# A change to a kernel

A Trainium2 kernel in raw Bass. Each change is traced through the code before it is run; then its result is given, and at the end why.

## The inputs

From the reference program:

~~~python
kernel_name = 'mk_cond_seq_d2_seqx_r8_99d3f7'
~~~

The reference program's inputs, by name, type and shape:

~~~text
x: float32 [8, 256, 128]
itok_B_34_63: int32 [8]
fside_Bx16xSxS_0: float32 [8, 16, 256, 256]
itok_B_0_15: int32 [8]
mask_Bx1xSxS_bk0: bool [8, 1, 256, 256]
L0_cond_W_ada: float32 [128, 256]
L0_cond_b_ada: float32 [256]
L0_cond_Wq: float32 [128, 128]
L0_cond_bq: float32 [128]
L0_cond_Wk: float32 [128, 128]
L0_cond_bk: float32 [128]
L0_cond_Wv: float32 [128, 128]
L0_cond_bv: float32 [128]
L0_cond_Wo: float32 [128, 128]
L0_cond_bo: float32 [128]
L0_cond_W1: float32 [128, 512]
L0_cond_b1: float32 [512]
L0_cond_W2: float32 [512, 128]
L0_cond_b2: float32 [128]
L0_cond_g2: float32 [128]
L0_cond_beta2: float32 [128]
L1_cond_down_W: float32 [32, 128]
L1_cond_down_b: float32 [32]
L1_cond_up_W: float32 [128, 32]
L1_cond_up_b: float32 [128]
L1_cond_expert_W: float32 [16, 32, 32]
L1_cond_expert_b: float32 [16, 32]
L1_cond_domain_emb: float32 [16, 32]
L1_cond_ln_gamma: float32 [128]
L1_cond_ln_beta: float32 [128]
~~~

## The kernel

This version passes the check below. Parts that the changes do not touch are left out, as marked.

~~~python
import concourse.bass as bass
from concourse import mybir
from contextlib import ExitStack
def cond_seq_kernel(nc, x, tstep, fside, domain, mask, wts, cols, rows, bo, down, up, expert,
                    identf, identb, out):
    fp32 = mybir.dt.float32
    bf16 = mybir.dt.bfloat16
    i32 = mybir.dt.int32
    u8 = mybir.dt.uint8
    ALU = mybir.AluOpType
    ACT = mybir.ActivationFunctionType
    B, S, D = x.shape
    H = fside.shape[1]
    HD = D // H
    P = 128
    QT = S // P
    FF = 4
    A = down.shape[1]
    NE = 16
    G = 4
    NG = H // G
    QS = float(HD) ** -0.5
    EPS = 1e-5
    MASKED = -3.0e38
    RING = 8
    NPT = 8
    NPARTS = 3
    KROWS = NPARTS * NPARTS * HD
    LAG = 4
# ... lines 30 to 32 left out
    RESCALE, STEPS_T = 4000.0, 100.0
    ROUND = 12582912.0
    ROUNDS = 3
    MAGIC = float(0x5F3759DF)
    parts_dram = nc.dram_tensor("parts_dram", [2, 2, NPARTS, HD, H, S], bf16).ap()
    ctx = ExitStack()
    with ctx:
        def sb(name, shape, dt=fp32):
            return ctx.enter_context(nc.sbuf_tensor(name, shape, dt))
        def sem(name):
            return ctx.enter_context(nc.semaphore(name))
        wts_sb = sb("wts_sb", [P, wts.shape[1]])
        WQ, WK, WV, WO = (wts_sb[:, i * D:(i + 1) * D] for i in range(4))
        WADA = wts_sb[:, 4 * D:6 * D]
# ... lines 47 to 51 left out
        def col(i, n=1, p=P):
            return cols_sb[0:p, i:i + n]
        rows_sb = sb("rows_sb", [P, 3, D])
# ... lines 55 to 71 left out
        vaug = sb("vaug", [P, 2, QT, H, 32])
        mask_sb = sb("mask_sb", [P, 2, QT, S], u8)
        maskb = sb("maskb", [P, 2, QT, S], bf16)
        F = sb("F", [P, RING, G, QT, S])
        mx = sb("mx", [P, 2, QT, H])
        nanfix = sb("nanfix", [P, 2, QT, H])
        PT = sb("PT", [P, NPT, QT, S])
# ... lines 79 to 100 left out
        qbias = sb("qbias", [P, 1])
        wsel = sb("wsel", [A, B, A])
        bsel = sb("bsel", [A, B])
        st3 = sb("st3", [P, B * QT, 6])
        mv3 = sb("mv3", [P, B * QT, 2])
        nt3 = sb("nt3", [P, 4, B * QT])
        y = x_sb
        banks = [ctx.enter_context(nc.psum_tensor(f"bank{i}", [P, 512], fp32)) for i in range(8)]
        SB = banks[0:2]
        ZB = banks[2:4]
        CB = banks[4]
        MA, MB, MC = banks[5:8]
        GROUPS = [(i, i + 1) for i in range(0, B - 2, 2)] + [(B - 2,), (B - 1,)]
        EB = ZB[0]
        UB = [SB[0], SB[1], ZB[1], CB, MB]
        names = """w_in w2_in w2_halved cols_in rows_in bo_in down_in up_in expert_in idf_in idb_in
            t_in dom_in ones_set pads_set stack_pads_set
            emb_x emb_sin emb_exp emb_silu ada_mm ada_ready dom_ready wsel_mm wsel_ready
            stats1 y1_seed nt1_step z1_ready t1_done x1T_ready qkp_done qk_ready rest_ready part2_ready parts_ready
            vp_done v_ready maskb_ready scores_done scores_read even_centered odd_centered
            nan_ready turned probs_ready ctx_done ctxA_ready tc_done rsum_fixed rsum_inv
            ctxn_ready tc2_done ctxT_ready o_done x2_ready stats2 y2_seed nt2_step z2_ready
            t2_done hT_ready ff1_done u_ready th_ready g_ready ff2_done x3_ready dn_done hid_ready
            ghid_ready eo_done eo_ready up_done st3_step y3_seed nt3_step y_step y_ready
            out_done""".split()
        sm = {n: sem(n) for n in names}
        x_in = [sem(f"x_in{i}") for i in range(B)]
        mask_in = [sem(f"mask_in{i}") for i in range(2)]
        f_in = [sem(f"f_in{i}") for i in range(RING)]
        q_in = [sem(f"q_in{i}") for i in range(2)]
        k_in = [sem(f"k_in{i}") for i in range(2)]
        parts_out = [sem(f"parts_out{i}") for i in range(2)]
        block = ctx.enter_context(nc.Block())
        STEPS = range(-1, B + 2)
        def item(n, back):
            return n - back if 0 <= n - back < B else None
        def turning(n, h):
            s = H * n + h - LAG
            return (s // H, s % H) if 0 <= s < B * H else None
        def using(n, h):
            s = H * n + h - LAG - (G - 1) - 2
            return (s // H, s % H // G) if 0 <= s < B * H and s % G == 0 else None
        def newton_seed(dve, mv, nt, stats_sem, seed_sem, v0, s0, n):
            dve.wait_ge(stats_sem, v0)
            nc.vector.tensor_scalar(nt[:, 2, :], mv, EPS, None, ALU.add).then_inc(seed_sem, 1)
            dve.wait_ge(seed_sem, s0 + 1)
            nc.vector.tensor_scalar(nt[:, 0, :], nt[:, 2, :], -0.5, None, ALU.mult).then_inc(seed_sem, 1)
            nc.vector.tensor_scalar(nt[:, 3, :].bitcast(i32), nt[:, 2, :].bitcast(i32), 1, None,
                                    ALU.logical_shift_right).then_inc(seed_sem, 1)
            dve.wait_ge(seed_sem, s0 + 3)
            nc.vector.tensor_scalar(nt[:, 1, :].bitcast(i32), nt[:, 3, :].bitcast(i32), -1.0, MAGIC,
                                    ALU.mult, ALU.add).then_inc(seed_sem, 1)
        def newton_round(dve, nt, step_sem, k):
            if k:
                dve.wait_ge(step_sem, 3 * k)
            nc.vector.tensor_tensor(out=nt[:, 2, :], in0=nt[:, 1, :], in1=nt[:, 1, :],
                                    op=ALU.mult).then_inc(step_sem, 1)
            dve.wait_ge(step_sem, 3 * k + 1)
            nc.vector.tensor_tensor(out=nt[:, 3, :], in0=nt[:, 2, :], in1=nt[:, 0, :],
                                    op=ALU.mult).then_inc(step_sem, 1)
            dve.wait_ge(step_sem, 3 * k + 2)
            nc.vector.scalar_tensor_tensor(nt[:, 1, :], nt[:, 3, :], 1.5, nt[:, 1, :],
                                           ALU.add, ALU.mult).then_inc(step_sem, 1)
        def newton_steps(dve, nt, seed_sem, s0, step_sem, k0):
            dve.wait_ge(seed_sem, s0)
            for r in range(ROUNDS):
                newton_round(dve, nt, step_sem, k0 + r)
        NSTEP = 3 * ROUNDS
        NSEED = 4
        @block.sync
        def _(sp):
            def load_x(b):
                sp.dma_start(x_sb[:, b, :, :], x[b].rearrange("(t p) d -> p t d", p=P)).then_inc(x_in[b], 16)
            def load_mask(b):
                if b >= 2:
                    sp.wait_ge(sm["maskb_ready"], b - 1)
                sp.dma_start(mask_sb[:, b % 2, :, :],
                             mask[b, 0].rearrange("(t p) k -> p t k", p=P)).then_inc(mask_in[b % 2], 16)
            def load_bias(b, g):
                r = (b * NG + g) % RING
                if b >= 2:
                    sp.wait_ge(sm["turned"], H * (b - 2) + G * (g + 1))
                sp.dma_start(F[:, r, :, :, :],
                             fside[b, G * g:G * (g + 1)].rearrange("h (t p) k -> p h t k", p=P)
                             ).then_inc(f_in[r], 16)
# ... lines 186 to 196 left out
            sp.dma_start(rows_sb[:, :, :], rows.rearrange("(o r) d -> o r d", o=1).to_broadcast([P, 3, D])
                         ).then_inc(sm["rows_in"], 16)
            sp.dma_start(dom_i[:, :], domain.rearrange("(o b) -> o b", o=1).to_broadcast([A + 1, B])
                         ).then_inc(sm["dom_in"], 16)
            sp.dma_start(expert_sb, expert).then_inc(sm["expert_in"], 16)
            for b in range(B):
                if b >= 1:
                    load_mask(b)
                    load_bias(b, 0)
                else:
                    sp.wait_ge(sm["stack_pads_set"], 1)
                for w in range(2):
                    sp.wait_ge(sm["parts_ready"], 2 * b + w + 1)
                    sp.dma_start(parts_dram[b % 2, w].rearrange("i d h s -> (d h) i s"),
                                 parts[:, w, :, :]).then_inc(parts_out[w], 16)
                if b >= 2:
                    sp.wait_ge(sm["scores_done"], H * (b - 1))
                pq = parts_dram[b % 2, 0].rearrange("i d h s -> (i d) (h s)")
                pk = parts_dram[b % 2, 1].rearrange("j d h s -> j d (h s)")
                sp.wait_ge(parts_out[0], 16 * (b + 1))
                sp.dma_start(qstack[0:KROWS, b % 2, :, :].rearrange("p h s -> p (h s)"),
                             pq.unsqueeze(0).to_broadcast([NPARTS, NPARTS * HD, H * S])
                             ).then_inc(q_in[b % 2], 16)
                sp.wait_ge(parts_out[1], 16 * (b + 1))
                for j in range(NPARTS):
                    sp.dma_start(kstack[j * NPARTS * HD:(j + 1) * NPARTS * HD, b % 2, :, :]
# ... lines 223 to 226 left out
                    load_bias(b, g)
                if b == 0:
                    sp.dma_start(wts_sb[:, 6 * D:], wts[:, 6 * D:]).then_inc(sm["w2_in"], 16)
                    sp.dma_start(bo_sb[:, :], bo).then_inc(sm["bo_in"], 16)
                    sp.dma_start(down_sb[:, :], down).then_inc(sm["down_in"], 16)
                    sp.dma_start(up_sb[:, :], up).then_inc(sm["up_in"], 16)
            for b in range(B):
                sp.wait_ge(sm["y_ready"], QT * (b + 1))
                sp.dma_start(out[b].rearrange("(t p) d -> p t d", p=P), y[:, b, :, :]).then_inc(sm["out_done"], 16)
            sp.wait_ge(sm["out_done"], 16 * B)
        @block.gpsimd
        def _(pool):
            pool.memset(ones_row[:, :], 1.0).then_inc(sm["pads_set"], 1)
            pool.wait_ge(sm["pads_set"], 1)
            for st in (qstack, kstack):
                last = pool.memset(st[64:P, :, :, :].rearrange("p n h s -> p (n h s)").bitcast(i32), 0)
            last.then_inc(sm["stack_pads_set"], 1)
            pool.wait_ge(sm["stack_pads_set"], 1)
            def center(n, h):
                r = (n * NG + h // G) % RING
                pool.wait_ge(sm["scores_read"], H * n + h + 1)
                z = F[:, r, h % G, :, :]
                pool.tensor_tensor(out=z, in0=z, in1=mx[:, n % 2, :, h:h + 1].to_broadcast([P, QT, S]),
                                   op=ALU.subtract).then_inc(sm["odd_centered"], 1)
            def nan_fix(n):
                if n >= 2:
                    pool.wait_ge(sm["rsum_fixed"], n - 1)
                pool.tensor_scalar(nanfix[:, n % 2, :, :], mx[:, n % 2, :, :], 2.0, 0.0,
                                   ALU.mult, ALU.mult).then_inc(sm["nan_ready"], 1)
            def qk_rest_out(b):
                pool.wait_ge(sm["qk_ready"], 4 * (b + 1))
                if b >= 1:
                    pool.wait_ge(sm["part2_ready"], b + 1)
                pool.tensor_tensor(out=qk_rest[:, :, :], in0=qkf[:, :, :], in1=parts[:, :, 0, :],
                                   op=ALU.subtract).then_inc(sm["rest_ready"], 1)
            def qk_part3(b, w):
                pool.wait_ge(sm["part2_ready"], b + 2)
                pool.tensor_tensor(out=parts[:, w, 2, :], in0=qk_rest[:, w, :], in1=parts[:, w, 1, :],
                                   op=ALU.subtract).then_inc(sm["parts_ready"], 1)
            def eo_ones(n):
                pool.wait_ge(sm["ctx_done"], NG * B)
                pool.wait_ge(sm["nan_ready"], B)
                pool.memset(eoT[A:A + 1, :, :], 1.0).then_inc(sm["pads_set"], 1)
                pool.wait_ge(sm["pads_set"], 2)
            table = {5: [(qk_rest_out, -1)], 7: [(lambda b: qk_part3(b, 0), -1)],
                     8: [(lambda b: qk_part3(b, 1), -1)], 15: [(nan_fix, 0)]}
            for n in STEPS:
                for h in range(H):
                    c = item(n, 0)
                    if c is not None and h % 2 == 1:
                        center(c, h)
                    for f, back in table.get(h, []):
                        c = item(n, back)
                        if c is not None and not (f is not nan_fix and c == 0):
                            f(c)
                if n == B:
                    eo_ones(n)
        @block.scalar
        def _(act):
            act.wait_ge(sm["emb_x"], 6)
            nc.scalar.activation(emb[:, 3, :], emb[:, 2, :], ACT.Sin).then_inc(sm["emb_sin"], 1)
            act.wait_ge(sm["emb_sin"], 1)
            nc.scalar.activation(emb[:, 4, :], emb[:, 3, :], ACT.Exp, scale=-1.0).then_inc(sm["emb_exp"], 1)
            act.wait_ge(sm["cols_in"], 16)
            nc.scalar.activation(qbias[:, :], col(BQ), ACT.Copy, scale=QS)
            def x1T_out(b):
                act.wait_ge(sm["t1_done"], b + 1)
                act.wait_ge(sm["ada_ready"], 2)
                nc.scalar.activation(x1T[:, b, :], MA[:, 0:S], ACT.Identity, bias=ada[:, 1, b:b + 1],
                                     scale=ada[:, 0, b:b + 1]).then_inc(sm["x1T_ready"], 1)
            def mask_bias(b):
                act.wait_ge(mask_in[b % 2], 16 * (b // 2 + 1))
                if b >= 2:
                    act.wait_ge(sm["scores_done"], H * (b - 1))
                nc.scalar.activation(maskb[:, b % 2, :, :], mask_sb[:, b % 2, :, :], ACT.Copy,
                                     scale=MASKED).then_inc(sm["maskb_ready"], 1)
            def qk_out(b):
                act.wait_ge(sm["qkp_done"], b + 1)
                if b >= 1:
                    act.wait_ge(sm["rest_ready"], b + 1)
                    for w in range(2):
                        act.wait_ge(parts_out[w], 16 * b)
                for w, bias, scale in ((0, qbias[:, :], QS), (1, col(BK), 1.0)):
                    for dst in (qkf[:, w, :], parts[:, w, 0, :]):
                        nc.scalar.activation(dst, MA[:, w * S:(w + 1) * S], ACT.Identity, bias=bias, scale=scale
                                             ).then_inc(sm["qk_ready"], 1)
            def probs(c, h):
                k = H * c + h
                act.wait_ge(sm["turned"], k + 1)
                if k == 0:
                    act.wait_ge(sm["wsel_mm"], 1)
                if k >= NPT:
                    act.wait_ge(sm["ctx_done"], (k - NPT) // G + 1)
                nc.scalar.activation(PT[:, k % NPT, :, :], ZB[k % 2][:, :].rearrange("p (t q) -> p t q", t=QT),
                                     ACT.Exp).then_inc(sm["probs_ready"], 1)
            def ctxA_out(c, j):
                act.wait_ge(sm["ctx_done"], NG * c + 2 * (j + 1))
                if c >= 1:
                    act.wait_ge(sm["tc_done"], 2 * c)
                nc.scalar.activation(ctxA[:, 2 * j:2 * j + 2, :],
                                     CB[:, :].rearrange("p (g q) -> p g q", g=2), ACT.Copy
                                     ).then_inc(sm["ctxA_ready"], 1)
            def ctxT_out(c):
                act.wait_ge(sm["tc2_done"], c + 1)
                if c >= 1:
                    act.wait_ge(sm["o_done"], c)
                nc.scalar.activation(ctxT[:, :], MB[:, 0:S], ACT.Copy).then_inc(sm["ctxT_ready"], 1)
            def x2_out(c):
                act.wait_ge(sm["o_done"], c + 1)
                if c >= 2:
                    act.wait_ge(sm["ff2_done"], c - 1)
                nc.scalar.activation(x2[:, c % 2, :, :], MC[:, 0:S].rearrange("p (t d) -> p t d", t=QT),
                                     ACT.Copy).then_inc(sm["x2_ready"], 1)
            def hT_out(c):
                act.wait_ge(sm["t2_done"], c + 1)
                if c >= 1:
                    act.wait_ge(sm["ff1_done"], 2 * c)
                nc.scalar.activation(hT[:, :], MB[:, S:2 * S], ACT.Identity, bias=col(BETA2), scale=col(G2)
                                     ).then_inc(sm["hT_ready"], 1)
            def th_out(c, j):
                act.wait_ge(sm["u_ready"], 2 * c + j + 1)
                if c >= 1:
                    act.wait_ge(sm["g_ready"], 2 * (c - 1) + j + 1)
                nc.scalar.activation(th[:, 2 * j:2 * j + 2, :], u[:, 2 * j:2 * j + 2, :], ACT.Tanh,
                                     scale=0.851).then_inc(sm["th_ready"], 1)
            def x3_out(c):
                act.wait_ge(sm["ff2_done"], c + 1)
                nc.scalar.activation(x3T[:, c, :], MA[:, 0:S], ACT.Identity, bias=col(B2)
                                     ).then_inc(sm["x3_ready"], 1)
            def hid_out(c):
                act.wait_ge(sm["dn_done"], c + 1)
                nc.scalar.activation(hid[:, c, :], MA[0:A, S:2 * S], ACT.Identity, bias=col(DOWNB, 1, A)
                                     ).then_inc(sm["hid_ready"], 1)
            def gelu(j):
                for b in GROUPS[j]:
                    act.wait_ge(sm["hid_ready"], b + 1)
                    nc.scalar.activation(ghid[:, b, :], hid[:, b, :], ACT.Gelu).then_inc(sm["ghid_ready"], 1)
            def eo_out(j):
                act.wait_ge(sm["eo_done"], j + 1)
                act.wait_ge(sm["ctx_done"], NG * B)
                for b in GROUPS[j]:
                    nc.scalar.activation(eoT[0:A, b, :], EB[0:A, (b % 2) * S:(b % 2 + 1) * S], ACT.Identity,
                                         bias=bsel[:, b:b + 1]).then_inc(sm["eo_ready"], 1)
            table = {0: [(x1T_out, -1)], 2: [(hT_out, 2), (qk_out, -1)],
                     6: [(lambda c: th_out(c, 0), 2)], 7: [(lambda c: th_out(c, 1), 2)],
                     9: [(mask_bias, -1)], 10: [(ctxT_out, 1), (x3_out, 2)],
                     12: [(x2_out, 1), (hid_out, 2)]}
            tail = {(B, 4): [(gelu, 0)], (B, 6): [(gelu, 1), (eo_out, 0)], (B, 8): [(gelu, 2)],
                    (B, 11): [(eo_out, 1)], (B, 12): [(eo_out, 2)],
                    (B, 14): [(gelu, 3), (eo_out, 3)], (B + 1, 13): [(gelu, 4), (eo_out, 4)]}
            for n in STEPS:
                for h in range(H):
                    t = turning(n, h)
                    if t is not None:
                        probs(*t)
                    w = using(n, h)
                    if w is not None and w[1] % 2 == 1:
                        ctxA_out(w[0], w[1] // 2)
                    for f, back in table.get(h, []):
                        c = item(n, back)
                        if c is not None:
                            f(c)
                    for f, j in tail.get((n, h), []):
                        f(j)
        @block.vector
        def _(dve):
            def stats1(t0, t1):
                for t in range(t0, t1):
                    if t % QT == 0:
                        dve.wait_ge(x_in[t // QT], 16)
                    nc.vector.bn_stats(st1[:, t, :], x_sb[:, t // QT, t % QT, :]).then_inc(sm["stats1"], 1)
                for t in range(t0, t1):
                    dve.wait_ge(sm["stats1"], t0 + t + 1)
                    nc.vector.bn_aggr(mv1[:, t, :], st1[:, t, :]).then_inc(sm["stats1"], 1)
            dve.wait_ge(sm["t_in"], 16)
            dve.wait_ge(sm["cols_in"], 16)
# ... lines 403 to 411 left out
            def link(ins, s="emb_silu"):
                chain[0] += 1
                ins.then_inc(sm[s], 1)
                dve.wait_ge(sm[s], chain[0])
# ... lines 416 to 421 left out
            nc.vector.tensor_scalar(emb[:, 1, :], col(PHASE).to_broadcast([P, B]), 6.283185307179586, None,
                                    ALU.mult).then_inc(sm["emb_x"], 1)
            dve.wait_ge(sm["emb_x"], 4)
            nc.vector.tensor_tensor(out=emb[:, 5, :], in0=emb[:, 0, :], in1=emb[:, 1, :], op=ALU.add
# ... lines 426 to 429 left out
            def norm1(b):
                if b >= 2:
                    dve.wait_ge(sm["t1_done"], b - 1)
                dve.wait_ge(sm["nt1_step"], NSTEP * (1 if b == 0 else 2))
                for t in range(QT):
                    k = b * QT + t
                    last = nc.vector.tensor_scalar(z1[:, b % 2, t, :], x_sb[:, b, t, :], mv1[:, k, 0:1],
                                                   nt1[:, 1, k:k + 1], ALU.subtract, ALU.mult)
                last.then_inc(sm["z1_ready"], 1)
# ... lines 439 to 467 left out
            def dlink(ins):
                dchain[0] += 1
                ins.then_inc(sm["dom_ready"], 1)
                dve.wait_ge(sm["dom_ready"], dchain[0])
# ... lines 472 to 477 left out
            dlink(nc.vector.tensor_scalar(dom[A:E1, 4, :], dom[A:E1, 2, :], -1.0, 1.0, ALU.mult, ALU.add))
            assert dchain[0] == 6
            stats1(QT, B * QT)
            newton_seed(dve, mv1[:, QT:, 1], nt1[:, :, QT:], sm["stats1"], sm["y1_seed"],
                        2 * B * QT, NSEED, (B - 1) * QT)
            newton_steps(dve, nt1[:, :, QT:], sm["y1_seed"], 2 * NSEED, sm["nt1_step"], ROUNDS)
            nc.vector.memset(vaug[:, :, :, :, :], 0.0).then_inc(sm["ones_set"], 1)
            dve.wait_ge(sm["ones_set"], 1)
            nc.vector.memset(vaug[:, :, :, :, HD:HD + 1], 1.0).then_inc(sm["ones_set"], 1)
            dve.wait_ge(sm["wsel_mm"], 1)
            nc.vector.tensor_copy(wsel[:, :, :].rearrange("a b o -> a o b"),
                                  MC[0:A, 0:A * B].rearrange("a (o b) -> a o b", b=B)
                                  ).then_inc(sm["wsel_ready"], 1)
            nc.vector.tensor_copy(bsel[:, :], MC[0:A, A * B:A * B + B]).then_inc(sm["wsel_ready"], 1)
            def scores(n, h):
                r = (n * NG + h // G) % RING
                dve.wait_ge(sm["scores_done"], H * n + h + 1)
                if h % G == 0:
                    dve.wait_ge(f_in[r], 16 * ((n * NG + h // G) // RING + 1))
                if h == 0 and n >= 2:
                    dve.wait_ge(sm["nan_ready"], n - 1)
                for t in range(QT):
                    last = nc.vector.tensor_tensor_reduce(
                        out=F[:, r, h % G, t, :], in0=SB[h % 2][:, t * S:(t + 1) * S], in1=F[:, r, h % G, t, :],
                        scale=1.0, scalar=-3.4e38, op0=ALU.add, op1=ALU.max,
                        accum_out=mx[:, n % 2, t, h:h + 1])
                last.then_inc(sm["scores_read"], 1)
            def center(n, h):
                r = (n * NG + h // G) % RING
                dve.wait_ge(sm["scores_read"], H * n + h + 1)
                for t in range(QT):
                    z = F[:, r, h % G, t, :]
                    last = nc.vector.tensor_scalar(z, z, mx[:, n % 2, t, h:h + 1], None, ALU.subtract)
                last.then_inc(sm["even_centered"], 1)
            def v_out(b):
                dve.wait_ge(sm["vp_done"], b + 1)
                dve.wait_ge(sm["rows_in"], 16)
                dve.wait_ge(sm["ones_set"], 2)
                if b >= 2:
                    dve.wait_ge(sm["ctx_done"], NG * (b - 1))
# ... lines 518 to 522 left out
                last.then_inc(sm["v_ready"], 1)
            def norm_ctx(c):
                dve.wait_ge(sm["tc_done"], 2 * (c + 1))
                dve.wait_ge(sm["nan_ready"], c + 1)
# ... lines 527 to 541 left out
            def stats2(c):
# ... lines 543 to 545 left out
                for t in range(QT):
                    nc.vector.bn_stats(st2[:, t, :], x2[:, c % 2, t, :]).then_inc(sm["stats2"], 1)
                for t in range(QT):
                    dve.wait_ge(sm["stats2"], 2 * QT * c + QT + t)
                    nc.vector.bn_aggr(mv2[:, c % 2, t, :], st2[:, t, :]).then_inc(sm["stats2"], 1)
                newton_seed(dve, mv2[:, c % 2, :, 1], nt2, sm["stats2"], sm["y2_seed"], 2 * QT * (c + 1),
                            NSEED * c, QT)
            def round2(c, r):
                if r == 0:
                    dve.wait_ge(sm["y2_seed"], NSEED * (c + 1))
                newton_round(dve, nt2, sm["nt2_step"], ROUNDS * c + r)
            def norm2(c):
                dve.wait_ge(sm["nt2_step"], NSTEP * (c + 1))
                if c >= 1:
                    dve.wait_ge(sm["t2_done"], c)
                for t in range(QT):
                    last = nc.vector.tensor_scalar(z2[:, t, :], x2[:, c % 2, t, :], mv2[:, c % 2, t, 0:1],
                                                   nt2[:, 1, t:t + 1], ALU.subtract, ALU.mult)
                last.then_inc(sm["z2_ready"], 1)
            def u_out(c, j):
                dve.wait_ge(sm["ff1_done"], 2 * c + j + 1)
                if c >= 1:
                    dve.wait_ge(sm["ff2_done"], c)
                nc.vector.tensor_tensor(out=u[:, 2 * j:2 * j + 2, :],
                                        in0=(MB, MC)[j][:, :].rearrange("p (f s) -> p f s", f=2),
                                        in1=col(B1 + 2 * j, 2).unsqueeze(2).to_broadcast([P, 2, S]),
                                        op=ALU.add).then_inc(sm["u_ready"], 1)
            def halve_w2(n):
                dve.wait_ge(sm["w2_in"], 16)
                nc.vector.tensor_scalar(W2, W2, 0.5, None, ALU.mult).then_inc(sm["w2_halved"], 1)
            def g_out(c, j):
                dve.wait_ge(sm["th_ready"], 2 * c + j + 1)
                uu = u[:, 2 * j:2 * j + 2, :]
                nc.vector.scalar_tensor_tensor(uu, th[:, 2 * j:2 * j + 2, :], 1.0, uu, ALU.add, ALU.mult
                                               ).then_inc(sm["g_ready"], 1)
            def qk_part2(b):
                dve.wait_ge(sm["rest_ready"], b + 2)
                nc.vector.tensor_copy(parts[:, :, 1, :], qk_rest[:, :, :]).then_inc(sm["part2_ready"], 1)
            def norm3(q):
                dve.wait_ge(sm["up_done"], q + 1)
                if q == 0:
                    dve.wait_ge(sm["rows_in"], 16)
                k0 = QT * GROUPS[q][0]
                tiles = range(k0, k0 + QT * len(GROUPS[q]))
                nt = nt3[:, :, k0:tiles.stop]
                def bank(i):
                    return UB[q][:, (i % (2 * QT)) * D:(i % (2 * QT) + 1) * D]
                for i in tiles:
                    nc.vector.bn_stats(st3[:, i, :], bank(i)).then_inc(sm["st3_step"], 1)
                for i in tiles:
                    dve.wait_ge(sm["st3_step"], k0 + i + 1)
                    nc.vector.bn_aggr(mv3[:, i, :], st3[:, i, :]).then_inc(sm["st3_step"], 1)
                newton_seed(dve, mv3[:, k0:tiles.stop, 1], nt, sm["st3_step"], sm["y3_seed"], 2 * tiles.stop,
                            NSEED * q, len(tiles))
                for i in tiles:
                    nc.vector.scalar_tensor_tensor(y[:, i // QT, i % QT, :], bank(i), mv3[:, i, 0:1],
                                                   rows_sb[:, 1, :], ALU.subtract, ALU.mult
                                                   ).then_inc(sm["y_step"], 1)
                newton_steps(dve, nt, sm["y3_seed"], NSEED * (q + 1), sm["nt3_step"], ROUNDS * q)
                dve.wait_ge(sm["nt3_step"], NSTEP * (q + 1))
                for i in tiles:
                    dve.wait_ge(sm["y_step"], i + 1)
                    yt = y[:, i // QT, i % QT, :]
                    nc.vector.scalar_tensor_tensor(yt, yt, nt3[:, 1, i:i + 1], rows_sb[:, 2, :],
                                                   ALU.mult, ALU.add).then_inc(sm["y_ready"], 1)
            table = {0: [(norm2, 2)], 4: [(lambda c: u_out(c, 0), 2)],
                     5: [(lambda c: u_out(c, 1), 2), (qk_part2, -1)],
                     6: [(v_out, 0)], 7: [(lambda c: g_out(c, 0), 2)], 8: [(lambda c: g_out(c, 1), 2)],
                     9: [(norm_ctx, 1)], 12: [(stats2, 1), (norm1, -2)], 13: [(lambda c: round2(c, 0), 1)],
                     14: [(lambda c: round2(c, 1), 1)], 15: [(lambda c: round2(c, 2), 1)]}
            tail = {(0, 15): [(halve_w2, 0)], (B, 10): [(norm3, 0)], (B + 1, 1): [(norm3, 1)],
                    (B + 1, 6): [(norm3, 2)], (B + 1, 9): [(norm3, 3)], (B + 1, 13): [(norm3, 4)]}
            for n in STEPS:
                for h in range(H):
                    c = item(n, 0)
                    if c is not None:
                        scores(c, h)
                        if h % 2 == 1:
                            center(c, h - 1)
                    for f, back in table.get(h, []):
                        c = item(n, back)
                        if c is not None and not (f is qk_part2 and c == 0):
                            f(c)
                    for f, j in tail.get((n, h), []):
                        f(j)
        @block.tensor
        def _(pe):
            mm = nc.tensor.matmul
            def turn(dst, src, start=True, stop=True):
                return mm(dst, src, idf[:, :], start=start, stop=stop, is_transpose=True)
            def turn_z1(b):
# ... lines 637 to 646 left out
            def project_qk(b):
                pe.wait_ge(sm["x1T_ready"], b + 1)
                mm(MA[:, 0:S], WQ, x1T[:, b, :], start=True, stop=True)
                mm(MA[:, S:2 * S], WK, x1T[:, b, :], start=True, stop=True).then_inc(sm["qkp_done"], 1)
            def project_v(b):
                pe.wait_ge(sm["qk_ready"], 4 * min(b + 2, B))
                for t in range(QT):
                    last = mm(MA[:, t * D:(t + 1) * D], x1T[:, b, t * P:(t + 1) * P], WV, start=True, stop=True)
                last.then_inc(sm["vp_done"], 1)
# ... lines 656 to 683 left out
            def context(c, g):
                pe.wait_ge(sm["probs_ready"], H * c + G * (g + 1))
                if g == 0:
                    pe.wait_ge(sm["v_ready"], c + 1)
                if g % 2 == 0 and NG * c + g >= 2:
                    pe.wait_ge(sm["ctxA_ready"], (NG * c + g) // 2)
                for kt in range(QT):
                    for j in range(G):
                        h = G * g + j
                        last = mm(CB[32 * j:32 * j + 32, (g % 2) * S:(g % 2 + 1) * S],
                                  vaug[:, c % 2, kt, h, :], PT[:, (H * c + h) % NPT, kt, :],
                                  start=(kt == 0), stop=(kt == QT - 1))
                last.then_inc(sm["ctx_done"], 1)
# ... lines 697 to 706 left out
            def turn_ctxn(c):
                pe.wait_ge(sm["ctxn_ready"], c + 1)
                for t in range(QT):
                    last = turn(MB[:, t * P:(t + 1) * P], ctxn[:, t, :])
                last.then_inc(sm["tc2_done"], 1)
# ... lines 712 to 722 left out
            def turn_z2(c):
                pe.wait_ge(sm["z2_ready"], c + 1)
                for t in range(QT):
                    last = turn(MB[:, S + t * P:S + (t + 1) * P], z2[:, t, :])
                last.then_inc(sm["t2_done"], 1)
            def ff1(c, j):
                if j == 0:
                    pe.wait_ge(sm["hT_ready"], c + 1)
                else:
                    pe.wait_ge(sm["x2_ready"], c + 1)
                for i in range(2):
                    f = 2 * j + i
                    last = mm((MB, MC)[j][:, i * S:(i + 1) * S], W1[:, f * P:(f + 1) * P], hT[:, :],
                              start=True, stop=True)
                last.then_inc(sm["ff1_done"], 1)
# ... lines 738 to 747 left out
            def down_project(c):
                pe.wait_ge(sm["x3_ready"], c + 1)
                if c == 0:
                    pe.wait_ge(sm["down_in"], 16)
                mm(MA[0:A, S:2 * S], down_sb[:, :], x3T[:, c, :], start=True, stop=True).then_inc(sm["dn_done"], 1)
# ... lines 753 to 765 left out
            mm(MC[0:A, A * B:A * B + B], expert_sb[:, A * A + A:A * A + 2 * A], dom[:, 3, :],
               start=False, stop=True).then_inc(sm["wsel_mm"], 1)
            def expert(j):
                if j == 0:
                    pe.wait_ge(sm["probs_ready"], H * B)
                else:
                    pe.wait_ge(sm["eo_ready"], GROUPS[j][0])
                for b in GROUPS[j]:
                    pe.wait_ge(sm["ghid_ready"], b + 1)
                    last = mm(EB[0:A, (b % 2) * S:(b % 2 + 1) * S], wsel[:, b, :], ghid[:, b, :],
                              start=True, stop=True)
                last.then_inc(sm["eo_done"], 1)
            def up_project(j):
                if j == 0:
                    pe.wait_ge(sm["up_in"], 16)
# ... lines 781 to 788 left out
                for b in GROUPS[j]:
                    pe.wait_ge(sm["eo_ready"], b + 1)
                    for t in range(QT):
                        o = UB[j][:, (b % 2 * QT + t) * D:(b % 2 * QT + t + 1) * D]
                        mm(o, eoT[:, b, t * P:(t + 1) * P], up_sb[:, :], start=True, stop=False)
                        last = turn(o, x3T[:, b, t * P:(t + 1) * P], start=False, stop=True)
                last.then_inc(sm["up_done"], 1)
            table = {0: [(turn_z1, -1)], 2: [(turn_z2, 2), (project_qk, -1)], 4: [(lambda c: ff1(c, 0), 2)],
                     5: [(project_v, 0), (lambda c: ff1(c, 1), 2)], 8: [(turn_ctx, 1)], 10: [(turn_ctxn, 1), (ff2, 2)],
                     12: [(out_project, 1), (down_project, 2)]}
            tail = {(B, 6): [(expert, 0)], (B, 9): [(up_project, 0), (expert, 1)],
                    (B, 11): [(up_project, 1), (expert, 2)], (B, 12): [(up_project, 2)],
                    (B, 14): [(expert, 3), (up_project, 3)], (B + 1, 13): [(expert, 4), (up_project, 4)]}
            for n in STEPS:
                for h in range(H):
                    c = item(n, 0)
                    if c is not None:
                        score(c, h)
                    t = turning(n, h)
                    if t is not None:
                        turn_scores(*t)
                    w = using(n, h)
                    if w is not None:
                        context(*w)
                    for f, back in table.get(h, []):
                        c = item(n, back)
                        if c is not None and not (f in (turn_z1, project_qk) and c == 0):
                            f(c)
                    for f, j in tail.get((n, h), []):
                        f(j)
def kernel(**inputs):
    import math
    import ml_dtypes
    import numpy as np
    import concourse.bacc as bacc
    from concourse import mybir
    from concourse.bass_utils import run_bass_kernel_spmd
    a = {k: np.asarray(v) for k, v in inputs.items()}
    f32 = np.float32
    B, S, D = a["x"].shape
    H = a["fside_Bx16xSxS_0"].shape[1]
    A = a["L1_cond_down_W"].shape[0]
    NE = a["L1_cond_expert_W"].shape[0]
    P, half = 128, D // 2
    freqs = np.exp(np.arange(half, dtype=f32) * f32(-math.log(10000.0) / (half - 1))).astype(f32)
    freq = np.concatenate([freqs, freqs])
    phase = np.concatenate([np.zeros(half, f32), np.full(half, 0.25, f32)])
    ecol = np.full(P, -1.0, f32)
    ecol[:NE] = np.arange(NE)
    L0 = lambda n: a["L0_cond_" + n]
    L1 = lambda n: a["L1_cond_" + n]
    w2 = L0("W2").reshape(4, P, D).transpose(1, 0, 2).reshape(P, 4 * D)
    by_dim = lambda v: v.reshape(*v.shape[:-1], H, D // H).swapaxes(-1, -2).reshape(v.shape)
    wts = np.concatenate([by_dim(L0("Wq")), by_dim(L0("Wk")), L0("Wv"), L0("Wo"), L0("W_ada"), L0("W1"), w2], axis=1)
    downb = np.zeros(P, f32)
    downb[:A] = L1("down_b")
    cols = np.stack([L0("b_ada")[:D], L0("b_ada")[D:], by_dim(L0("bq")), by_dim(L0("bk")), L0("g2"), L0("beta2"), L0("b2"),
                     freq, phase, ecol, downb, *L0("b1").reshape(4, P)], axis=1)
    rows = np.stack([L0("bv"), L1("ln_gamma"), L1("ln_beta")])
    expert = np.zeros((A + 1, A * A + 2 * A), f32)
    expert[:NE, :A * A] = L1("expert_W").reshape(NE, A * A)
    expert[A, :A * A] = np.eye(A, dtype=f32).reshape(-1)
    expert[:NE, A * A:A * A + A] = L1("expert_b")
    expert[:NE, A * A + A:] = L1("domain_emb")
    up = np.concatenate([L1("up_W").T, L1("up_b")[None, :]], axis=0)
    arrays = {
        "x": a["x"], "tstep": a["itok_B_34_63"], "fside": a["fside_Bx16xSxS_0"], "domain": a["itok_B_0_15"],
        "mask": a["mask_Bx1xSxS_bk0"], "wts": wts, "cols": cols, "rows": rows,
        "bo": L0("bo")[None, :], "down": L1("down_W").T, "up": up, "expert": expert,
        "identf": np.eye(P, dtype=f32), "identb": np.eye(P, dtype=f32).astype(ml_dtypes.bfloat16),
    }
    nc = bacc.Bacc("TRN2", target_bir_lowering=False, num_devices=1)
    named, args = {}, []
    for name, v in arrays.items():
        v = np.ascontiguousarray(v)
        named[f"in_{name}"] = v
        args.append(nc.dram_tensor(f"in_{name}", v.shape, mybir.dt.from_np(v.dtype), kind="ExternalInput").ap())
    args.append(nc.dram_tensor("out_0", (B, S, D), mybir.dt.float32, kind="ExternalOutput").ap())
    cond_seq_kernel(nc, *args)
    r = run_bass_kernel_spmd(nc, [named], core_ids=[0])
    return r.results[0]["out_0"]
~~~

## The check

Each version is built for the chip and then run in the instruction-level simulator with its race detector on. The run must end, and the outputs must be finite and agree with the reference within bounds. A version can fail by a data race, a semaphore race, a deadlock, NaN or inf, wrong values, a read of memory that it has not written, or a refusal by the build. The simulator fills memory that was never written with NaN and refuses most reads of bytes that still belong to an earlier tile.

## Change 1, to the kernel above

~~~diff
--- before.py
+++ after.py
@@ -104,6 +104,7 @@
         st3 = sb("st3", [P, B * QT, 6])
         mv3 = sb("mv3", [P, B * QT, 2])
         nt3 = sb("nt3", [P, 4, B * QT])
+        nmr3 = sb("nmr3", [P, B * QT])
         y = x_sb
         banks = [ctx.enter_context(nc.psum_tensor(f"bank{i}", [P, 512], fp32)) for i in range(8)]
         SB = banks[0:2]
@@ -111,6 +112,7 @@
         CB = banks[4]
         MA, MB, MC = banks[5:8]
         GROUPS = [(i, i + 1) for i in range(0, B - 2, 2)] + [(B - 2,), (B - 1,)]
+        NE3 = B - 2
         EB = ZB[0]
         UB = [SB[0], SB[1], ZB[1], CB, MB]
         names = """w_in w2_in w2_halved cols_in rows_in bo_in down_in up_in expert_in idf_in idb_in
@@ -122,6 +124,7 @@
             ctxn_ready tc2_done ctxT_ready o_done x2_ready stats2 y2_seed nt2_step z2_ready
             t2_done hT_ready ff1_done u_ready th_ready g_ready ff2_done x3_ready dn_done hid_ready
             ghid_ready eo_done eo_ready up_done st3_step y3_seed nt3_step y_step y_ready
+            nmr_ready y_norm last_step last_ready
             out_done""".split()
         sm = {n: sem(n) for n in names}
         x_in = [sem(f"x_in{i}") for i in range(B)]
@@ -131,7 +134,7 @@
         k_in = [sem(f"k_in{i}") for i in range(2)]
         parts_out = [sem(f"parts_out{i}") for i in range(2)]
         block = ctx.enter_context(nc.Block())
-        STEPS = range(-1, B + 2)
+        STEPS = range(-1, B + 1)
         def item(n, back):
             return n - back if 0 <= n - back < B else None
         def turning(n, h):
@@ -230,10 +233,16 @@
                     sp.dma_start(bo_sb[:, :], bo).then_inc(sm["bo_in"], 16)
                     sp.dma_start(down_sb[:, :], down).then_inc(sm["down_in"], 16)
                     sp.dma_start(up_sb[:, :], up).then_inc(sm["up_in"], 16)
-            for b in range(B):
-                sp.wait_ge(sm["y_ready"], QT * (b + 1))
-                sp.dma_start(out[b].rearrange("(t p) d -> p t d", p=P), y[:, b, :, :]).then_inc(sm["out_done"], 16)
-            sp.wait_ge(sm["out_done"], 16 * B)
+            for q, items in enumerate(GROUPS):
+                b0, nb = items[0], len(items)
+                if b0 < NE3:
+                    sp.wait_ge(sm["y_ready"], q + 1)
+                else:
+                    sp.wait_ge(sm["last_ready"], QT * (b0 - NE3 + 1))
+                sp.dma_start(out[b0:b0 + nb].rearrange("b (t p) d -> p (b t) d", p=P),
+                             y[:, b0:b0 + nb, :, :].rearrange("p b t d -> p (b t) d")
+                             ).then_inc(sm["out_done"], 16)
+            sp.wait_ge(sm["out_done"], 16 * len(GROUPS))
         @block.gpsimd
         def _(pool):
             pool.memset(ones_row[:, :], 1.0).then_inc(sm["pads_set"], 1)
@@ -242,6 +251,9 @@
                 last = pool.memset(st[64:P, :, :, :].rearrange("p n h s -> p (n h s)").bitcast(i32), 0)
             last.then_inc(sm["stack_pads_set"], 1)
             pool.wait_ge(sm["stack_pads_set"], 1)
+            pool.memset(vaug[:, :, :, :, :], 0.0).then_inc(sm["ones_set"], 1)
+            pool.wait_ge(sm["ones_set"], 1)
+            pool.memset(vaug[:, :, :, :, HD:HD + 1], 1.0).then_inc(sm["ones_set"], 1)
             def center(n, h):
                 r = (n * NG + h // G) % RING
                 pool.wait_ge(sm["scores_read"], H * n + h + 1)
@@ -268,6 +280,14 @@
                 pool.wait_ge(sm["nan_ready"], B)
                 pool.memset(eoT[A:A + 1, :, :], 1.0).then_inc(sm["pads_set"], 1)
                 pool.wait_ge(sm["pads_set"], 2)
+            def gamma_beta(j):
+                yt = y[:, 2 * j:2 * j + 2, :, :].rearrange("p b t d -> p (b t) d")
+                pool.wait_ge(sm["y_norm"], 2 * QT * (j + 1))
+                pool.tensor_tensor(out=yt, in0=yt, in1=rows_sb[:, 1:2, :].to_broadcast([P, 2 * QT, D]),
+                                   op=ALU.mult).then_inc(sm["y_step"], 1)
+                pool.wait_ge(sm["y_step"], j + 1)
+                pool.tensor_tensor(out=yt, in0=yt, in1=rows_sb[:, 2:3, :].to_broadcast([P, 2 * QT, D]),
+                                   op=ALU.add).then_inc(sm["y_ready"], 1)
             table = {5: [(qk_rest_out, -1)], 7: [(lambda b: qk_part3(b, 0), -1)],
                      8: [(lambda b: qk_part3(b, 1), -1)], 15: [(nan_fix, 0)]}
             for n in STEPS:
@@ -279,8 +299,9 @@
                         c = item(n, back)
                         if c is not None and not (f is not nan_fix and c == 0):
                             f(c)
-                if n == B:
-                    eo_ones(n)
+            eo_ones(B)
+            for j in range(NE3 // 2):
+                gamma_beta(j)
         @block.scalar
         def _(act):
             act.wait_ge(sm["emb_x"], 6)
@@ -367,13 +388,24 @@
                 for b in GROUPS[j]:
                     nc.scalar.activation(eoT[0:A, b, :], EB[0:A, (b % 2) * S:(b % 2 + 1) * S], ACT.Identity,
                                          bias=bsel[:, b:b + 1]).then_inc(sm["eo_ready"], 1)
+            def norm3_out(j):
+                act.wait_ge(sm["nmr_ready"], 1)
+                for i in range(2 * QT * j, 2 * QT * (j + 1)):
+                    t = i % (2 * QT)
+                    nc.scalar.activation(y[:, i // QT, i % QT, :], UB[j][:, t * D:(t + 1) * D], ACT.Identity,
+                                         bias=nmr3[:, i:i + 1], scale=nt3[:, 1, i:i + 1]
+                                         ).then_inc(sm["y_norm"], 1)
             table = {0: [(x1T_out, -1)], 2: [(hT_out, 2), (qk_out, -1)],
                      6: [(lambda c: th_out(c, 0), 2)], 7: [(lambda c: th_out(c, 1), 2)],
-                     9: [(mask_bias, -1)], 10: [(ctxT_out, 1), (x3_out, 2)],
-                     12: [(x2_out, 1), (hid_out, 2)]}
-            tail = {(B, 4): [(gelu, 0)], (B, 6): [(gelu, 1), (eo_out, 0)], (B, 8): [(gelu, 2)],
-                    (B, 11): [(eo_out, 1)], (B, 12): [(eo_out, 2)],
-                    (B, 14): [(gelu, 3), (eo_out, 3)], (B + 1, 13): [(gelu, 4), (eo_out, 4)]}
+                     9: [(mask_bias, -1)], 10: [(x3_out, 2), (ctxT_out, 1)],
+                     12: [(x2_out, 1)], 13: [(hid_out, 2)]}
+            y2, z = B - 2, B - 1
+            drain = {(B, 3): [(hT_out, y2), (gelu, 0)],
+                     (B, 5): [(th_out, y2, 0), (th_out, y2, 1), (eo_out, 0), (gelu, 1), (ctxT_out, z), (eo_out, 1),
+                              (gelu, 2), (x2_out, z), (x3_out, y2), (eo_out, 2), (hid_out, y2),
+                              (gelu, 3), (hT_out, z), (eo_out, 3), (th_out, z, 0), (th_out, z, 1),
+                              (norm3_out, 0), (norm3_out, 1), (norm3_out, 2), (x3_out, z), (hid_out, z),
+                              (gelu, 4), (eo_out, 4)]}
             for n in STEPS:
                 for h in range(H):
                     t = turning(n, h)
@@ -382,12 +414,12 @@
                     w = using(n, h)
                     if w is not None and w[1] % 2 == 1:
                         ctxA_out(w[0], w[1] // 2)
-                    for f, back in table.get(h, []):
+                    for f, back in table.get(h, []) if n < B else []:
                         c = item(n, back)
                         if c is not None:
                             f(c)
-                    for f, j in tail.get((n, h), []):
-                        f(j)
+                    for f, *args in drain.get((n, h), []):
+                        f(*args)
         @block.vector
         def _(dve):
             def stats1(t0, t1):
@@ -481,9 +513,6 @@
             newton_seed(dve, mv1[:, QT:, 1], nt1[:, :, QT:], sm["stats1"], sm["y1_seed"],
                         2 * B * QT, NSEED, (B - 1) * QT)
             newton_steps(dve, nt1[:, :, QT:], sm["y1_seed"], 2 * NSEED, sm["nt1_step"], ROUNDS)
-            nc.vector.memset(vaug[:, :, :, :, :], 0.0).then_inc(sm["ones_set"], 1)
-            dve.wait_ge(sm["ones_set"], 1)
-            nc.vector.memset(vaug[:, :, :, :, HD:HD + 1], 1.0).then_inc(sm["ones_set"], 1)
             dve.wait_ge(sm["wsel_mm"], 1)
             nc.vector.tensor_copy(wsel[:, :, :].rearrange("a b o -> a o b"),
                                   MC[0:A, 0:A * B].rearrange("a (o b) -> a o b", b=B)
@@ -581,10 +610,24 @@
             def qk_part2(b):
                 dve.wait_ge(sm["rest_ready"], b + 2)
                 nc.vector.tensor_copy(parts[:, :, 1, :], qk_rest[:, :, :]).then_inc(sm["part2_ready"], 1)
+            def norm3_stats(j):
+                dve.wait_ge(sm["up_done"], j + 1)
+                k0 = 2 * QT * j
+                for t in range(2 * QT):
+                    nc.vector.bn_stats(st3[:, k0 + t, :], UB[j][:, t * D:(t + 1) * D]).then_inc(sm["st3_step"], 1)
+                for t in range(2 * QT):
+                    dve.wait_ge(sm["st3_step"], 2 * k0 + 2 * QT + t + 1)
+                    nc.vector.bn_aggr(mv3[:, k0 + t, :], st3[:, k0 + t, :]).then_inc(sm["st3_step"], 1)
+            def norm3_inv(n):
+                m = QT * NE3
+                newton_seed(dve, mv3[:, 0:m, 1], nt3[:, :, 0:m], sm["st3_step"], sm["y3_seed"], 2 * m, 0, m)
+                newton_steps(dve, nt3[:, :, 0:m], sm["y3_seed"], NSEED, sm["nt3_step"], 0)
+                dve.wait_ge(sm["nt3_step"], NSTEP)
+                nc.vector.scalar_tensor_tensor(nmr3[:, 0:m], mv3[:, 0:m, 0], -1.0, nt3[:, 1, 0:m],
+                                               ALU.mult, ALU.mult).then_inc(sm["nmr_ready"], 1)
             def norm3(q):
                 dve.wait_ge(sm["up_done"], q + 1)
-                if q == 0:
-                    dve.wait_ge(sm["rows_in"], 16)
+                r = q - NE3 // 2 + 1
                 k0 = QT * GROUPS[q][0]
                 tiles = range(k0, k0 + QT * len(GROUPS[q]))
                 nt = nt3[:, :, k0:tiles.stop]
@@ -593,28 +636,33 @@
                 for i in tiles:
                     nc.vector.bn_stats(st3[:, i, :], bank(i)).then_inc(sm["st3_step"], 1)
                 for i in tiles:
-                    dve.wait_ge(sm["st3_step"], k0 + i + 1)
+                    dve.wait_ge(sm["st3_step"], tiles.stop + i + 1)
                     nc.vector.bn_aggr(mv3[:, i, :], st3[:, i, :]).then_inc(sm["st3_step"], 1)
                 newton_seed(dve, mv3[:, k0:tiles.stop, 1], nt, sm["st3_step"], sm["y3_seed"], 2 * tiles.stop,
-                            NSEED * q, len(tiles))
+                            NSEED * r, len(tiles))
                 for i in tiles:
                     nc.vector.scalar_tensor_tensor(y[:, i // QT, i % QT, :], bank(i), mv3[:, i, 0:1],
                                                    rows_sb[:, 1, :], ALU.subtract, ALU.mult
-                                                   ).then_inc(sm["y_step"], 1)
-                newton_steps(dve, nt, sm["y3_seed"], NSEED * (q + 1), sm["nt3_step"], ROUNDS * q)
-                dve.wait_ge(sm["nt3_step"], NSTEP * (q + 1))
+                                                   ).then_inc(sm["last_step"], 1)
+                newton_steps(dve, nt, sm["y3_seed"], NSEED * (r + 1), sm["nt3_step"], ROUNDS * r)
+                dve.wait_ge(sm["nt3_step"], NSTEP * (r + 1))
                 for i in tiles:
-                    dve.wait_ge(sm["y_step"], i + 1)
+                    dve.wait_ge(sm["last_step"], i - QT * NE3 + 1)
                     yt = y[:, i // QT, i % QT, :]
                     nc.vector.scalar_tensor_tensor(yt, yt, nt3[:, 1, i:i + 1], rows_sb[:, 2, :],
-                                                   ALU.mult, ALU.add).then_inc(sm["y_ready"], 1)
+                                                   ALU.mult, ALU.add).then_inc(sm["last_ready"], 1)
             table = {0: [(norm2, 2)], 4: [(lambda c: u_out(c, 0), 2)],
                      5: [(lambda c: u_out(c, 1), 2), (qk_part2, -1)],
                      6: [(v_out, 0)], 7: [(lambda c: g_out(c, 0), 2)], 8: [(lambda c: g_out(c, 1), 2)],
                      9: [(norm_ctx, 1)], 12: [(stats2, 1), (norm1, -2)], 13: [(lambda c: round2(c, 0), 1)],
                      14: [(lambda c: round2(c, 1), 1)], 15: [(lambda c: round2(c, 2), 1)]}
-            tail = {(0, 15): [(halve_w2, 0)], (B, 10): [(norm3, 0)], (B + 1, 1): [(norm3, 1)],
-                    (B + 1, 6): [(norm3, 2)], (B + 1, 9): [(norm3, 3)], (B + 1, 13): [(norm3, 4)]}
+            y2, z = B - 2, B - 1
+            drain = {(0, 15): [(halve_w2, 0)],
+                     (B, 0): [(norm2, y2), (u_out, y2, 0), (u_out, y2, 1), (g_out, y2, 0), (g_out, y2, 1),
+                              (norm_ctx, z), (norm3_stats, 0), (stats2, z), (round2, z, 0), (round2, z, 1),
+                              (round2, z, 2), (norm2, z), (norm3_stats, 1), (norm3_stats, 2),
+                              (u_out, z, 0), (u_out, z, 1), (norm3_inv, 0), (g_out, z, 0), (g_out, z, 1),
+                              (norm3, 3), (norm3, 4)]}
             for n in STEPS:
                 for h in range(H):
                     c = item(n, 0)
@@ -622,12 +670,12 @@
                         scores(c, h)
                         if h % 2 == 1:
                             center(c, h - 1)
-                    for f, back in table.get(h, []):
+                    for f, back in table.get(h, []) if n < B else []:
                         c = item(n, back)
                         if c is not None and not (f is qk_part2 and c == 0):
                             f(c)
-                    for f, j in tail.get((n, h), []):
-                        f(j)
+                    for f, *args in drain.get((n, h), []):
+                        f(*args)
         @block.tensor
         def _(pe):
             mm = nc.tensor.matmul
@@ -794,11 +842,14 @@
                         last = turn(o, x3T[:, b, t * P:(t + 1) * P], start=False, stop=True)
                 last.then_inc(sm["up_done"], 1)
             table = {0: [(turn_z1, -1)], 2: [(turn_z2, 2), (project_qk, -1)], 4: [(lambda c: ff1(c, 0), 2)],
-                     5: [(project_v, 0), (lambda c: ff1(c, 1), 2)], 8: [(turn_ctx, 1)], 10: [(turn_ctxn, 1), (ff2, 2)],
-                     12: [(out_project, 1), (down_project, 2)]}
-            tail = {(B, 6): [(expert, 0)], (B, 9): [(up_project, 0), (expert, 1)],
-                    (B, 11): [(up_project, 1), (expert, 2)], (B, 12): [(up_project, 2)],
-                    (B, 14): [(expert, 3), (up_project, 3)], (B + 1, 13): [(expert, 4), (up_project, 4)]}
+                     5: [(project_v, 0), (lambda c: ff1(c, 1), 2)], 8: [(turn_ctx, 1)],
+                     10: [(ff2, 2), (turn_ctxn, 1)], 12: [(out_project, 1)], 13: [(down_project, 2)]}
+            y2, z = B - 2, B - 1
+            drain = {(B, 3): [(turn_z2, y2)], (B, 4): [(ff1, y2, 0)], (B, 5): [(ff1, y2, 1)],
+                     (B, 6): [(expert, 0), (turn_ctx, z), (up_project, 0), (expert, 1), (turn_ctxn, z),
+                              (out_project, z), (up_project, 1), (ff2, y2), (expert, 2), (down_project, y2),
+                              (up_project, 2), (turn_z2, z), (expert, 3), (ff1, z, 0), (ff1, z, 1),
+                              (up_project, 3), (ff2, z), (down_project, z), (expert, 4), (up_project, 4)]}
             for n in STEPS:
                 for h in range(H):
                     c = item(n, 0)
@@ -810,12 +861,12 @@
                     w = using(n, h)
                     if w is not None:
                         context(*w)
-                    for f, back in table.get(h, []):
+                    for f, back in table.get(h, []) if n < B else []:
                         c = item(n, back)
                         if c is not None and not (f in (turn_z1, project_qk) and c == 0):
                             f(c)
-                    for f, j in tail.get((n, h), []):
-                        f(j)
+                    for f, *args in drain.get((n, h), []):
+                        f(*args)
 def kernel(**inputs):
     import math
     import ml_dtypes
~~~

### Trace

1. Hunks in order.
   - New SBUF tensor `nmr3` [P, B*QT]. New `NE3 = B - 2`. New semaphores `nmr_ready`, `y_norm`, `last_step`, `last_ready`. `STEPS` ends one step sooner.
   - Sync: one output DMA per group, waiting on `y_ready` or `last_ready`.
   - Pool: takes over the two `vaug` memsets (`ones_set`). `eo_ones` follows the loop, then `gamma_beta` works on `y` and `rows_sb`.
   - Scalar: `norm3_out` reads `UB[0..2]` and writes `y`. Table entries are reordered and `drain` replaces `tail`.
   - Vector: loses the memsets and gains `norm3_stats` and `norm3_inv`. `norm3` has new counts on `st3_step`, `last_step` and `last_ready`. New drain.
   - Tensor: `ff2` goes before `turn_ctxn`, `down_project` moves to 13, and there is a new drain.

2. Sizes. The five-entry `UB` and the indexing of `GROUPS` up to 4 fit B=8: groups (0,1), (2,3), (4,5), (6,), (7,). The shape [8, 16, 256, 256] of `fside_Bx16xSxS_0` gives H=16. `UB[j]` holds 2*QT tiles of D in 512 columns, and MA holds 2*S, so QT=2, S=256, D=128. NE3=6. `nmr3` adds 64 bytes per partition, which is negligible.

3. `vaug` move. Is `vaug` written before `v_out`? `v_out` waits `ones_set` >= 2. Pool clears, waits `ones_set` 1, then writes the ones column and increments to 2. Pool waits on nothing from Vector at that point. The wait `dve.wait_ge(sm["ones_set"], 1)` left together with its memset. Closed by the wait for 2.

4. `rows_sb` on Pool. `gamma_beta` has no `rows_in` wait. It waits `y_norm`, which Scalar raises after `nmr_ready`, which Vector raises after `v_out` has waited `rows_in` 16. The chain orders it. Both operands are SBUF, so they are legal for Pool. Its in-place multiply and add use the same partitions, and `y_step` j+1 separates them.

5. Steady-state reorder. Does `hid_out` at 13 still precede the next MA writer, `turn_z1` at the next step's h=0? `turn_z1` and `turn_scores` are partly left out, so no guard inside them is claimed. `down_project` still waits `x3_ready`, and `x3_out` and `ctxT_out` swapped in the same sense as `ff2` and `turn_ctxn`, so no crossed wait appears between the two queues there.

6. Drain, first part. The last turn is at (B,3) and the last context at (B,5).
   - Vector at (B,0): `norm2(6)` gives z2_ready 7.
   - Tensor (B,3): `turn_z2(6)` gives t2_done 7. Scalar (B,3): `hT_out(6)` gives hT_ready 7.
   - Tensor: `ff1(6,0)` and `ff1(6,1)` give ff1_done 13 and 14. Vector `u_out` follows, Scalar `th_out` follows after `ctxA_out(7,1)` (ctx_done 32), and Vector `g_out` reaches g_ready 14.
   - Tensor (B,6): `expert(0)` needs ghid_ready 2, given by `gelu(0)` at (B,3). `turn_ctx(7)` lets `norm_ctx(7)` run. `up_project(0)` needs eo_ready 2 from `eo_out(0)`. On the printed lines nothing is circular, and up_done reaches 1.

7. `norm3_stats(0)`, which Vector reaches next. Lines:
   `nc.vector.bn_stats(st3[:, k0 + t, :], ...).then_inc(sm["st3_step"], 1)` for t in 0..3, then
   `dve.wait_ge(sm["st3_step"], 2 * k0 + 2 * QT + t + 1)` before each `bn_aggr`, which also increments.
   With j=0, k0=0: the four bn_stats bring `st3_step` to 4. The wait for t=0 is 0+4+0+1 = 5. The fifth increment belongs to the `bn_aggr` that stands behind this wait. Can anything else supply it?

8. Other incrementers of `st3_step`: only `norm3`, also on Vector and later in the same drain list, after `norm3_inv`. No printed line of another engine increments it, and the left-out parts lie in other functions. The value stays at 4.

9. Compare constants of the earlier code to test the count. The old `norm3` waited `k0 + i + 1`; for i=k0=0 that is 1, available after the first bn_stats. `stats2` waits `2 * QT * c + QT + t`; for c=0, t=0 that is 2 with two bn_stats issued, so also reachable. The new formula has both the full-group term and the +1. For t=0 it asks for one more than the group supplies.

10. The same for later groups. j=1 would have k0=4: 8 + 4 = 12 present, wait 13. In `norm3(3)`: tiles 12 and 13, `tiles.stop` 14; 24 + 2 = 26 present, wait 14+12+1 = 27. Each is unreachable by one as well.

11. What stands behind the block. `stats2(7)` never runs, so z2_ready stays 7 and Tensor stops at `turn_z2(7)`. `nmr_ready` never rises, so `norm3_out` and `gamma_beta` never run. `y_ready` stays 0, and Sync waits on `y_ready` 1 for the first output DMA.

12. Remaining places, briefly.
   - `norm3_inv` waits 2*12 = 24 increments, seed base 0, `nt3_step` 9: consistent if reached.
   - `norm3` with r=1,2 uses seeds 4 and 8 and rounds 3 and 6: consistent.
   - `last_step` waits i-12+1, and `last_ready` needs 2 and 4: consistent.
   - `norm3_out` reads `UB[j]` after `nmr_ready`, so after Vector's reads of those banks.
   - Sync's group DMA covers b0..b0+nb with matching (b t) order.

13. Weighing. The wait for 5 against four available increments is certain on every schedule, since the only supplier sits behind it on the same queue. No earlier race or bad read was found in the printed lines; bank guards inside `turn_ctx` and `up_project` are left out. The forecast is a run that stops in the drain with Vector stuck on `st3_step` >= 5.

Verdict before the run: it deadlocks (chance of passing: 3 in 100).

### Result

The version deadlocked.

~~~text
DeadlockException: Deadlock detected!
simulate(): machine quiescent with 19 timeline(s) still parked — deadlock:
  core 0 I-1155: parked on SemWait { wait: SyncWait { sync_type: semaphore, id: 160, ant_name: Some("t2_done"), wait_mode: sem_ge_imm, wait_value: Some(8), wait_reg: None }, receive_overhead_ns: 4 }
  core 0 I-230: parked on SemWait { wait: SyncWait { sync_type: semaphore, id: 178, ant_name: Some("y_ready"), wait_mode: sem_ge_imm, wait_value: Some(1), wait_reg: None }, receive_overhead_ns: 0 }
  core 0 I-2482: parked on SemWait { wait: SyncWait { sync_type: semaphore, id: 174, ant_name: Some("st3_step"), wait_mode: sem_ge_imm, wait_value: Some(5), wait_reg: None }, receive_overhead_ns: 7 }
  core 0 I-446: parked on SemWait { wait: SyncWait { sync_type: semaphore, id: 180, ant_name: Some("y_norm"), wait_mode: sem_ge_imm, wait_value: Some(4), wait_reg: None }, receive_overhead_ns: 35 }
[cut]
~~~

## Trying a fix

Step 7 found this fault: I-2482 is parked on `st3_step` >= 5, while four `bn_stats` supply 4 and the fifth increment stands behind the wait. Step 10 gives the same surplus in `norm3`. Dropping both `+ 1` terms makes each wait equal the increments already issued.

~~~diff
--- before.py
+++ after.py
@@ -617,5 +617,5 @@
                     nc.vector.bn_stats(st3[:, k0 + t, :], UB[j][:, t * D:(t + 1) * D]).then_inc(sm["st3_step"], 1)
                 for t in range(2 * QT):
-                    dve.wait_ge(sm["st3_step"], 2 * k0 + 2 * QT + t + 1)
+                    dve.wait_ge(sm["st3_step"], 2 * k0 + 2 * QT + t)
                     nc.vector.bn_aggr(mv3[:, k0 + t, :], st3[:, k0 + t, :]).then_inc(sm["st3_step"], 1)
             def norm3_inv(n):
@@ -637,5 +637,5 @@
                     nc.vector.bn_stats(st3[:, i, :], bank(i)).then_inc(sm["st3_step"], 1)
                 for i in tiles:
-                    dve.wait_ge(sm["st3_step"], tiles.stop + i + 1)
+                    dve.wait_ge(sm["st3_step"], tiles.stop + i)
                     nc.vector.bn_aggr(mv3[:, i, :], st3[:, i, :]).then_inc(sm["st3_step"], 1)
                 newton_seed(dve, mv3[:, k0:tiles.stop, 1], nt, sm["st3_step"], sm["y3_seed"], 2 * tiles.stop,
~~~

The first waits become 4, 12, 20, 26 and 28, each equal to the increments issued before it, and each later one counts one more `bn_aggr`. All statistics of a group are therefore complete before aggregation. The patch adds no memory and no new semaphore. The drain behind the stop has not yet run, and left-out guards in `up_project`, `turn_ctx` and `ff2` could hide a second fault; the printed orders show no cycle, so a pass is likelier. Chance of passing: 86 in 100.

The patched version passed the check.

The pass confirms that removing both `+ 1` terms cures the fault and that the drain behind it completes; the patched version was not run on a chip. Neither hunk is proven alone. The forecast's "4, 12, 20, 26 and 28" ends wrongly: for `norm3(4)` the first wait is 16+14 = 30. The waits order more than needed: each takes in every `bn_stats` of the group and, after the first, the preceding `bn_aggr`, while a `bn_aggr` reads the output of only its own tile's `bn_stats`.

## Why change 1 failed

The rule comes from the code: a wait may not need an increment that only a later instruction of its own queue supplies. Before the change, `norm3` waited for `k0 + i + 1`, a count reached once the matching `bn_stats` had finished. A chip would hang too (not run); the Trainium skill's page on debugging hangs lists unsatisfiable semaphore waits as a cause.

The trace in hindsight. The forecast of a deadlock was right. Step 7 decided it, and step 8 closed off every other printed supplier. Step 10 recounts correctly for j=1 and for `norm3(3)`, though neither was reached in the failing run. Step 11's stalled Pool and its Sync wait match the message, which also prints Scalar's park on `t2_done` 8, a consequence of Tensor stopping at `turn_z2(7)`. Steps 5 and 6 lean on partly left-out functions such as `turn_z1`, `turn_ctx` and `up_project`; the patched version's pass settles the remaining drain order for the simulator.

To carry over. When a two-pass loop shares one semaphore between both passes, compare the first wait of the second pass with the increments issued before it. Neither that wait nor a later one may need an increment that only the instruction it guards, or one behind that on the same queue, supplies.
